# A change to a kernel

A Trainium2 kernel in Tile. Each change is traced through the code before it is run; then its result is given, and at the end why.

## The kernel

This version passes the check below. Parts that the changes do not touch are left out, as marked.

~~~python
from collections import defaultdict
from contextlib import ExitStack
from functools import partial
from types import SimpleNamespace
import concourse.bass as bass
import concourse.tile as tile
from concourse import mybir
from concourse._compat import with_exitstack
F32 = mybir.dt.float32
AF = mybir.ActivationFunctionType
ALU = mybir.AluOpType
AX = mybir.AxisListType
PSUM = bass.MemoryType.PSUM
DRAM = bass.MemoryType.DRAM
P = 128
T = 512
DG = 32
# ... lines 18 to 23 stand in the diff
    nc = tc.nc
    x = a["x"]
    B, C, H, W = x.shape
    L = H * W
    NCH = L // T
    DI = a["mlp_w1T"].shape[1]
    NH = DI // P
    NS = (a["x_wT"].shape[1] - a["dt_wT"].shape[0]) // 2
    NG = NS // SQ
    ND = P // DG
    R = a["dt_wT"].shape[0]
    NX = R + 2 * NS
    KC = a["conv_wT"].shape[0]
    HALO = KC - 1
    WF = W // 2 + 1
# ... lines 39 to 44 stand in the diff
        eng = (nc.sync, nc.scalar)[loads[0] % 2]
        loads[0] += 1
        eng.dma_start(out=t, in_=src)
        return t
    def col(name):
        n = a[name].shape[0] // P
        return const(name, [P, n], a[name].rearrange("(j p) -> p j", p=P))
    w1 = const("w1", [P, DI], a["mlp_w1T"])
    b1 = col("mlp_b1")
    w2 = const("w2", [P, NH, C], a["mlp_w2T"].rearrange("(j p) c -> p j c", p=P))
    b2 = col("mlp_b2")
    win = const("win", [P, 2 * DI], a["in_wT"])
    cb = col("conv_b")
    wx = const("wx", [P, NH, NX], a["x_wT"].rearrange("(j p) r -> p j r", p=P))
    wdt = const("wdt", [R, DI], a["dt_wT"])
    bdt = col("dt_b")
    alog = const("alog", [P, NH * NG * ND], a["alog_q"])
    sel = const("sel", [P, DG], a["c_sel"])
    dvec = col("D")
    wo = const("wo", [P, NH, C], a["out_wT"].rearrange("(j p) c -> p j c", p=P))
    gnw = col("gn_w")
    gnb = col("gn_b")
    ident = const("ident", [P, P], a["c_ident"])
    g0 = const("g0", [P, P], a["c_g0"])
    g1 = const("g1", [P, P], a["c_g1"])
    gam = col("gn_gamma")
    bet = col("gn_beta")
    wagg = const("wagg", [P, 2, C], a["agg_wT"].rearrange("(j p) o -> p j o", p=P))
    bagg = col("agg_b")
    wwg = const("wwg", [P, NF], a["wg_wT"])
    bwg = const("bwg", [P, NF], a["wg_b"].partition_broadcast(P))
    resw = const("resw", [P, 1], a["residual_weight"].partition_broadcast(P))
    eps = cpool.tile([P, 1], F32, tag="eps", name="eps")
    nc.vector.memset(eps, EPS)
    ones = cpool.tile([P, P], F32, tag="ones", name="ones")
    nc.vector.memset(ones, 1.0)
    amat = cpool.tile([P, NH * NG * ND], F32, tag="amat", name="amat")
    nc.scalar.activation(amat, alog, AF.Exp)
    nc.vector.tensor_scalar_mul(amat, amat, -1.0)
    diag = cpool.tile([P, NH, P], F32, tag="diag", name="diag")
    for j in range(NH):
        nc.vector.tensor_scalar_mul(diag[:, j, :], ident, dvec[:, j : j + 1])
    wck = cpool.tile([P, KC, DI], F32, tag="wck", name="wck")
    with tc.tile_pool(name="taps", bufs=1) as taps:
        cwb = taps.tile([P, KC, DI], F32, tag="cwb", name="cwb")
        nc.sync.dma_start(out=cwb, in_=a["conv_wT"].partition_broadcast(P))
        for t in range(KC):
            nc.vector.tensor_mul(wck[:, t, :], win[:, 0:DI], cwb[:, t, :])
    weff0 = cpool.tile([P, C], F32, tag="weff0", name="weff0")
    nc.vector.tensor_scalar_mul(weff0, wagg[:, 0, :], gam[:, 0:1])
    nc.vector.scalar_tensor_tensor(weff0, wagg[:, 1, :], gam[:, 1:2], weff0, ALU.mult, ALU.add)
    bias0 = cpool.tile([P, 1], F32, tag="bias0", name="bias0")
    wts = [cpool.tile([P, NF], F32, tag=f"wts{b}", name=f"wts{b}") for b in range(B)]
# ... lines 98 to 103 stand in the diff
def block0(tc, s):
    nc, B, NCH, NH, NS, NG, ND, R, NX, KC, HALO, C, L, NF, DI = (
        s.nc, s.B, s.NCH, s.NH, s.NS, s.NG, s.ND, s.R, s.NX, s.KC, s.HALO, s.C, s.L, s.NF, s.DI,
    )
    NT = T // P
    with ExitStack() as ctx:
        def pool(name, bufs, **kw):
            return ctx.enter_context(tc.tile_pool(name=name, bufs=bufs, **kw))
        p1 = pool("p1", 1)
        p2 = pool("p2", 2)
# ... lines 114 to 133 stand in the diff
            b, i = divmod(k, NCH)
            d = st[k] = {}
            ps = {}
            def load():
                xt = d["xt"] = p1.tile([P, T], F32, tag="xt", name=f"xt_{k}")
                nc.sync.dma_start(out=xt, in_=s.xflat[b, :, i * T : (i + 1) * T])
            def h1_mm():
                for j in range(NH):
                    ps["h", j] = psum(f"h1_{k}_{j}")
                    nc.tensor.matmul(ps["h", j], s.w1[:, j * P : (j + 1) * P], d["xt"], start=True, stop=True)
            def h1_act():
                d["h1"] = p1.tile([P, NH, T], F32, tag="hd", name=f"h1_{k}")
                for j in range(NH):
                    nc.scalar.activation(d["h1"][:, j, :], ps["h", j], AF.Relu, bias=s.b1[:, j : j + 1])
            def xm_mm():
                ps["xm"] = psum(f"xm_{k}")
                for j in range(NH):
                    nc.tensor.matmul(ps["xm"], s.w2[:, j, :], d["h1"][:, j, :], start=j == 0, stop=j == NH - 1)
            def xm_act():
                xm = d["xm"] = p2.tile([P, HALO + T], F32, tag="xm", name=f"xm_{k}")
                if i == 0:
                    nc.vector.memset(xm[:, 0:HALO], 0.0)
                else:
                    nc.scalar.copy(xm[:, 0:HALO], st[k - 1]["xm"][:, T : T + HALO])
                nc.scalar.activation(xm[:, HALO:], ps["xm"], AF.Identity, bias=s.b2)
            def z_mm():
                for j in range(NH):
                    ps["z", j] = psum(f"z_{k}_{j}")
                    w = s.win[:, DI + j * P : DI + (j + 1) * P]
                    nc.tensor.matmul(ps["z", j], w, d["xm"][:, HALO:], start=True, stop=True)
            def z_act():
                d["zs"] = p2.tile([P, NH, T], F32, tag="zs", name=f"zs_{k}", bufs=3)
                for j in range(NH):
                    nc.scalar.copy(d["zs"][:, j, :], ps["z", j])
            def cv_mm(j):
                ps["cv", j] = psum(f"cv_{k}_{j}")
                for t in range(KC):
                    w = s.wck[:, t, j * P : (j + 1) * P]
                    nc.tensor.matmul(ps["cv", j], w, d["xm"][:, t : t + T], start=t == 0, stop=t == KC - 1)
            def silu_act():
                u = d["u"] = p2.tile([P, NH, T], F32, tag="u", name=f"u_{k}")
                for j in range(NH):
# ... lines 176 to 182 stand in the diff
                    )
            def xd_act():
                xd = d["xd"] = p2.tile([NX, T], F32, tag="xd", name=f"xd_{k}")
                nc.scalar.copy(xd, ps["xd"][0:NX, :])
                bc = d["bc"] = dbc.tile([2, NS, T], F32, tag="bc", name=f"bc_{k}")
                nc.sync.dma_start(out=bc.rearrange("q s t -> (q s) t"), in_=xd[R:NX, :])
            def bc_load():
                for q, tag in enumerate("BC"):
                    t = d[tag] = p2.tile([P, NG - 1 + q, T], F32, tag=f"r{tag}", name=f"r{tag}_{k}")
                    for g in range(1 - q, NG):
                        rows = d["bc"][q, g * SQ : (g + 1) * SQ, :]
                        nc.sync.dma_start(out=t[:, g - 1 + q, :], in_=rows.partition_broadcast(DG))
            def dt_mm():
                for j in range(NH):
                    ps["dt", j] = psum(f"dt_{k}_{j}")
                    nc.tensor.matmul(
                        ps["dt", j], s.wdt[:, j * P : (j + 1) * P], d["xd"][0:R, :], start=True, stop=True
                    )
            def dt_act():
                delta = d["delta"] = p1.tile([P, NH, T], F32, tag="hd", name=f"delta_{k}")
                d["dd"] = dbc.tile([2, DI, T], F32, tag="dd", name=f"dd_{k}")
                for j in range(NH):
                    nc.scalar.activation(delta[:, j, :], ps["dt", j], AF.Softplus, bias=s.bdt[:, j : j + 1])
                for j in range(NH):
                    nc.sync.dma_start(out=d["dd"][0, j * P : (j + 1) * P, :], in_=delta[:, j, :])
            def xd_turn():
                ps["xt"] = turned(f"xdt_{k}")
                for t in range(NT):
                    nc.tensor.transpose(ps["xt"][:, t, 0:NX], d["xd"][:, t * P : (t + 1) * P], s.ident[0:NX, 0:NX])
            def xd_turn_act():
                d["xdt"] = p1.tile([P, NT, NX], F32, tag="xdt", name=f"xdt_{k}")
                nc.scalar.copy(d["xdt"], ps["xt"][:, :, 0:NX])
            def du_turn(h):
                ps["dut"] = turned(f"dut_{k}_{h}")
                for t in range(2):
                    for j in range(NH):
                        at = (2 * h + t) * P
                        nc.tensor.transpose(
                            ps["dut"][:, 2 * t + j, :], d["du"][:, j, at : at + P], s.ident
                        )
            def bt_act(h, n0, n1):
                if h == n0 == 0:
                    d["bt"] = p2.tile([P, NT, NH * ND, DG, SQ], F32, tag="bt", name=f"bt_{k}")
                for n in range(n0, n1):
                    t, q = divmod(n, SQ)
                    src = ps["dut"][:, 2 * t : 2 * t + 2, :].rearrange("p j (g d) -> p (j g) d", d=DG)
                    nc.scalar.activation(
                        d["bt"][:, 2 * h + t, :, :, q], src, AF.Copy, scale=d["xdt"][:, 2 * h + t, R + q : R + q + 1]
                    )
            def du_pool(j):
# ... lines 233 to 235 left out
                nc.gpsimd.tensor_tensor(du, d["delta"][:, j, :], d["u"][:, j, :], ALU.mult)
                nc.sync.dma_start(out=d["dd"][1, j * P : (j + 1) * P, :], in_=du)
            def rep_load(j):
                for q, tag in enumerate(("delta", "du")):
                    t = d[tag, j] = p2.tile([P, ND, T], F32, tag=f"r{tag}", name=f"r{tag}_{k}_{j}")
# ... lines 241 to 243 left out
            return [
                (-9, "pe", load), (-7, "pe", h1_mm), (-6, "act", h1_act), (-5, "pe", xm_mm), (-4, "act", xm_act),
                (-3, "pe", z_mm), (-1, "act", z_act), (0, "pe", partial(cv_mm, 0)), (1, "pe", partial(cv_mm, 1)),
                (2, "act", silu_act), (3, "pe", xd_mm), (4, "act", xd_act), (5, "pe", dt_mm), (5, "pe", xd_turn),
                (5, "act", bc_load), (6, "act", dt_act), (7, "act", xd_turn_act), (7, "pool", partial(du_pool, 0)),
                (7, "pool", partial(du_pool, 1)), (8, "pe", partial(du_turn, 0)), (9, "act", partial(rep_load, 0)),
                (8, "pool", partial(bt_act, 0, 0, 1)), (9, "act", partial(bt_act, 0, 1, 5)),
                (10, "act", partial(bt_act, 0, 5, 8)), (11, "pe", partial(du_turn, 1)),
                (11, "pool", partial(bt_act, 1, 0, 1)), (12, "act", partial(bt_act, 1, 1, 2)),
                (13, "act", partial(bt_act, 1, 2, 5)), (14, "act", partial(bt_act, 1, 5, 8)),
                (16, "pe", partial(rep_load, 1)),
            ]
        def turned(n):
            return pst.tile([P, NT, P], F32, tag="pt", name=f"pt_{n}")
        def norming(k):
            return k >= NCH and 2 <= k % NCH < 2 + NCH // 2
        def place(r, p):
            return (p - r) % ND
        def dbu(u):
# ... lines 263 to 265 left out
            hb = d["hb", j, r] = hpool.tile([P, ND, T], F32, tag="hb", name=f"hb_{k}_{j}_{r}")
            p = 1
            while p < NG:
                m = place(r, p)
                n = min(NG - p, ND - m)
                nc.gpsimd.tensor_tensor(
                    hb[:, p : p + n, :], d["du", j][:, m : m + n, :], d["B"][:, p - 1 : p - 1 + n, :], ALU.mult
                )
                p += n
        def pair(n):
            k, r = divmod(n, NP)
# ... lines 277 to 279 left out
        def dbu_turn(n):
            k, j, r, p = pair(n)
            d = st[k]
            if p == 0:
                b = d["b0"] = psd.tile([P, T], F32, tag="b0", name=f"b0_{k}_{j}_{r}")
# ... lines 285 to 287 left out
        def exps(n):
            k, j, r, p = pair(n)
            d = st[k]
            if p:
                da = psd.tile([P, 2, T], F32, tag="da", name=f"da_{k}_{j}_{r}_{p}")
                d["da", p] = [da[:, 0, :], da[:, 1, :]]
                d["h", j, r] = da
            else:
                d["da", p] = [
                    p2.tile([P, T], F32, tag="da", name=f"da0_{k}_{j}_{r}"),
                    psd.tile([P, T], F32, tag="da1", name=f"da1_{k}_{j}_{r}"),
                ]
            for q in range(2):
                m = place(r, p + q)
                c = (j * NG + p + q) * ND + m
                nc.scalar.activation(d["da", p][q], d["delta", j][:, m, :], AF.Exp, scale=s.amat[:, c : c + 1])
        def scans(n):
# ... lines 305 to 307 left out
            das = d.pop(("da", p))
            ps = d.pop(("h", j, r)) if p else None
            dve = p > 0 and not ((k % 2 or norming(k)) and j == 1 and r == 2)
            last = d["last", j, r, p] = tiny.tile([P, 2], F32, tag=f"st{j}_{r}_{p}", name=f"st_{k}_{j}_{r}_{p}")
            h = ps if dve else p2.tile([P, 2, T], F32, tag="h", name=f"h_{k}_{j}_{r}_{p}")
            for q in range(2):
                b = hb[:, q, :] if p + q else d.pop("b0")
                init = 0.0 if k % NCH == 0 else st[k - 1]["last", j, r, p][:, q : q + 1]
                nc.vector.tensor_tensor_scan(h[:, q, :], das[q], b, init, ALU.mult, ALU.add)
            eng = nc.vector if dve else nc.gpsimd
            eng.tensor_tensor(hb, h, d["C"][:, p : p + 2, :], ALU.mult)
            nc.scalar.copy(last, h[:, :, T - 1])
        def sums(u):
            k, r = divmod(u, NH * NG)
            j, r = divmod(r, NG)
            d = st[k]
            if r == 0:
                y = d["y", j] = psy.tile([P, T], F32, tag="y", name=f"y_{k}_{j}")
                nc.tensor.matmul(y, s.diag[:, j, :], d["u"][:, j, :], start=True, stop=False)
            y = d["y", j]
            for p in range(ND):
                m = place(r, p)
                nc.tensor.matmul(
                    y[m * DG : (m + 1) * DG, :], s.sel, d["hb", j, r][:, p, :], start=False, stop=r == NG - 1
                )
        def post(k):
            b, i = divmod(k, NCH)
            d = st[k]
            def gate(j):
                nc.vector.tensor_mul(d["zs"][:, j, :], d["zs"][:, j, :], d["y", j])
            def o_mm():
                d["po"] = psum(f"o_{k}")
                for j in range(NH):
# ... lines 341 to 348 stand in the diff
            def o_stats():
                nc.vector.bn_stats(stats[b][:, i, :], d["o"])
                st.pop(k - 1, None)
            return [
# ... lines 353 to 479 stand in the diff
            todo[n - 1, "turn"].append(partial(dbu_turn, n))
            todo[n, "scans"].append(partial(scans, n))
            if n % 2 == 0:
                todo[n - 2, "dbu"].append(partial(dbu, n // 2))
            else:
                todo[n + 2, "sums"].append(partial(sums, n // 2))
        slots = [n for n, _ in todo]
        with tc.manual_schedule():
            for n in range(min(slots), max(slots) + 1):
# ... lines 489 to 601 stand in the diff
    p0 = {k[len("L0_conv_"):]: x for k, x in v.items() if k.startswith("L0_conv_")}
    p1 = {k[len("L1_conv_"):]: x for k, x in v.items() if k.startswith("L1_conv_")}
    _, C, H, W = v["x"].shape
    out = {
        "x": v["x"],
        "mlp_w1T": p0["mlp_w1"].T,
        "mlp_w2T": p0["mlp_w2"].T,
        "in_wT": p0["in_proj_w"].T,
        "conv_wT": p0["conv_w"][:, 0, :].T,
        "alog_q": p0["A_log"].reshape(2, 4, 32, 4, 4).transpose(2, 4, 0, 3, 1).reshape(128, 32),
        "x_wT": p0["x_proj_w"].T,
        "dt_wT": p0["dt_proj_w"].T,
        "dt_b": p0["dt_proj_b"],
        "out_wT": p0["out_proj_w"].T,
        "agg_wT": p1["agg_w"].T,
        "wg_wT": p1["wg_w"].T,
        "residual_weight": p1["residual_weight"].reshape(1),
    }
    for k in ("mlp_b1", "mlp_b2", "conv_b", "D", "gn_w", "gn_b"):
        out[k] = p0[k]
    for k in ("gn_gamma", "gn_beta", "agg_b", "wg_b", "filt_w"):
        out[k] = p1[k]
    def groups(n):
        g = np.arange(C) // (C // n)
        return (g[:, None] == g[None, :]) * (n / C)
    def angle(n, rows, cols):
# ... lines 628 to 644 stand in the diff
    return {k: np.ascontiguousarray(x) for k, x in out.items()}
def kernel(**inputs):
    import numpy as _np
    import concourse.bacc as _bacc
    from concourse.bass_utils import run_bass_kernel_spmd as _run
    nc = _bacc.Bacc("TRN2", target_bir_lowering=False, num_devices=1)
    arrays, args = {}, {}
    for name, v in _layout(inputs).items():
        arrays[f"in_{name}"] = v
        args[name] = nc.dram_tensor(f"in_{name}", v.shape, mybir.dt.from_np(v.dtype), kind="ExternalInput").ap()
    shape = arrays["in_x"].shape
    out = nc.dram_tensor("out_0", shape, F32, kind="ExternalOutput").ap()
    with tile.TileContext(nc) as tc:
# ... lines 658 to 660 left out
~~~

## The check

Each version is built for the chip and then run in the instruction-level simulator with its race detector on. The run must end, and the outputs must be finite and agree with the reference within bounds. A version can fail by a data race, a semaphore race, a deadlock, NaN or inf, wrong values, a read of memory that it has not written, or a refusal by the build. The simulator fills memory that was never written with NaN and refuses most reads of bytes that still belong to an earlier tile. Tile gives a tile its slot at its first write; tiles of one tag take their slots in the order in which the code first writes them, while other ready work may be reordered; a deadlock over slots is found when the kernel is built.

## Change 1, to the kernel above

~~~diff
--- before.py
+++ after.py
@@ -18,6 +18,7 @@
 SQ = 4
 NP = 16
 CC = 8
+KEEP = 4
 EPS = 1e-5
 @with_exitstack
 def kernel_body(ctx: ExitStack, tc: tile.TileContext, a: dict, out: bass.AP):
@@ -39,6 +40,8 @@
     NF = a["wg_wT"].shape[1]
     cpool = ctx.enter_context(tc.tile_pool(name="const", bufs=1))
     dpool = ctx.enter_context(tc.tile_pool(name="dram", bufs=1, space=DRAM))
+    spool = ctx.enter_context(tc.tile_pool(name="stats", bufs=2))
+    opool = ctx.enter_context(tc.tile_pool(name="outs", bufs=2, space=DRAM))
     loads = [0]
     def const(name, shape, src):
         t = cpool.tile(shape, F32, tag=name, name=name)
@@ -98,6 +101,7 @@
     x1 = [dpool.tile([C, H, W], F32, tag=f"x1_{b}", name=f"x1_{b}") for b in range(B)]
     x1flat = [t.rearrange("c h w -> c (h w)") for t in x1]
     xflat = x.rearrange("b c h w -> b c (h w)")
+    stats, outs = {}, {}
     shared = SimpleNamespace(**{k: v for k, v in locals().items() if k not in ("ctx", "tc")})
     block0(tc, shared)
     block1(tc, shared)
@@ -114,20 +118,20 @@
         hpool = pool("hb", 4)
         tiny = pool("tiny", 2)
         dbc = pool("dbc", 2, space=DRAM)
-        dob = pool("dob", 2, space=DRAM)
         psp = pool("psp", 2, space=PSUM)
         psy = pool("psy", 1, space=PSUM)
         pst = pool("pst", 1, space=PSUM)
         psd = pool("psd", 1, space=PSUM)
         def psum(n):
             return psp.tile([P, T], F32, tag="pp", name=f"pp_{n}")
+        def turn_bank(n):
+            return pst.tile([P, T], F32, tag="pt", name=f"pt_{n}")
         pb0 = psum("bias0")
         for j in range(2):
             nc.tensor.matmul(pb0[:, 0:1], s.wagg[:, j, :], s.bet[:, j : j + 1], start=j == 0, stop=j == 1)
         nc.vector.tensor_add(s.bias0, pb0[:, 0:1], s.bagg)
         st = {}
-        stats = {}
-        outs = {}
+        stats, outs = s.stats, s.outs
         def replicated(ap):
             return ap.rearrange("d (o t) -> d o t", o=1).to_broadcast([DG, SQ, T])
         def pre(k):
@@ -176,7 +180,7 @@
                     nc.scalar.activation(u[:, j, :], ps["cv", j], AF.Silu, bias=s.cb[:, j : j + 1])
                 nc.scalar.activation(d["zs"], d["zs"], AF.Silu)
             def xd_mm():
-                ps["xd"] = pst.tile([P, T], F32, tag="pt", name=f"pt_xd_{k}")
+                ps["xd"] = turn_bank(f"xd_{k}")
                 for j in range(NH):
                     nc.tensor.matmul(
                         ps["xd"][0:NX, :], s.wx[:, j, :], d["u"][:, j, :], start=j == 0, stop=j == NH - 1
@@ -341,8 +345,8 @@
                     nc.tensor.matmul(d["po"], s.wo[:, j, :], d["zs"][:, j, :], start=j == 0, stop=j == NH - 1)
             def o_act():
                 if i == 0:
-                    stats[b] = tiny.tile([P, NCH, 6], F32, tag="stats", name=f"stats_{b}")
-                    outs[b] = dob.tile([C, L], F32, tag="ob", name=f"ob_{b}")
+                    stats[b] = s.spool.tile([P, NCH, 6], F32, tag="stats", name=f"stats_{b}")
+                    outs[b] = s.opool.tile([C, L], F32, tag="ob", name=f"ob_{b}")
                 d["o"] = p2.tile([P, T], F32, tag="o", name=f"o_{k}", bufs=3)
                 nc.scalar.copy(d["o"], d["po"])
                 nc.sync.dma_start(out=outs[b][:, i * T : (i + 1) * T], in_=d["o"])
@@ -353,127 +357,23 @@
                 (26, "dve", partial(gate, 0)), (34, "dve", partial(gate, 1)), (36, "pe", o_mm), (37, "act", o_act),
                 (50, "dve", o_stats),
             ]
-        def group_norm(b, mat, which, stat, at, then):
-            g = {}
-            def small(n, m=1):
-                g[n] = tiny.tile([P, m], F32, tag=n, name=f"{n}_{which}_{b}")
-                return g[n]
-            def aggregate():
-                nc.vector.bn_aggr(small("mv", 2), stat().rearrange("p n q -> p (n q)"))
-            def mean_mm():
-                ps = g["ps"] = psum(f"gm_{which}_{b}")
-                nc.tensor.matmul(ps[:, 0:1], mat, g["mv"][:, 0:1], start=True, stop=True)
-            def spread_act():
-                mv = g["mv"]
-                nc.scalar.copy(small("mean"), g["ps"][:, 0:1])
-                q = small("q")
-                nc.scalar.activation(q, mv[:, 0:1], AF.Square, scale=-1.0, bias=g["mean"])
-                nc.scalar.activation(q, q, AF.Identity, bias=mv[:, 1:2])
-            def var_mm():
-                ps = g["ps"] = psum(f"gv_{which}_{b}")
-                nc.tensor.matmul(ps[:, 0:1], mat, g["q"], start=True, stop=True)
-            def root_act():
-                nc.scalar.activation(small("rstd"), g["ps"][:, 0:1], AF.Sqrt, bias=s.eps)
-            def invert():
-                nc.vector.reciprocal(g["rstd"], g["rstd"])
-                then(g["mean"], g["rstd"])
-            return [
-                (at, "dve", aggregate), (at, "end", mean_mm), (at + 1, "act", spread_act), (at + 3, "pe", var_mm),
-                (at + 3, "act", root_act), (at + 3, "dve", invert),
-            ]
-        def finish(b):
-            g = {}
-            def start(mean, rstd):
-                for n in ("scale", "bias"):
-                    g[n] = tiny.tile([P, 1], F32, tag=n, name=f"{n}_{b}")
-                nc.scalar.activation(g["scale"], s.gnw, AF.Identity, scale=rstd)
-                nc.scalar.activation(g["bias"], mean, AF.Identity, scale=g["scale"])
-                nc.scalar.activation(g["bias"], g["bias"], AF.Identity, scale=-1.0, bias=s.gnb)
-                g["stat"] = tiny.tile([P, NCH, 6], F32, tag="stats1", name=f"stats1_{b}")
-            def norm_load(i):
-                xr = g["x", i] = p2.tile([P, T], F32, tag="xr", name=f"xr_{b}_{i}")
-                o = g["o", i] = p2.tile([P, T], F32, tag="o", name=f"of_{b}_{i}", bufs=3)
-                nc.sync.dma_start(out=xr, in_=s.xflat[b, :, i * T : (i + 1) * T])
-                nc.sync.dma_start(out=o, in_=outs[b][:, i * T : (i + 1) * T])
-            def norm_act(i):
-                g["n", i] = psum(f"n_{b}_{i}")
-                nc.scalar.activation(g["n", i], g["o", i], AF.Silu, bias=g["bias"], scale=g["scale"])
-            def norm_dve(i):
-                o = g.pop(("o", i))
-                nc.vector.tensor_add(o, g.pop(("n", i)), g.pop(("x", i)))
-                nc.vector.bn_stats(g["stat"][:, i, :], o)
-                nc.sync.dma_start(out=s.x1flat[b][:, i * T : (i + 1) * T], in_=o)
-            def middle(mean, rstd):
-                g["mean"] = mean
-                g["weff"] = tiny.tile([P, C], F32, tag="weff", name=f"weff_{b}")
-                nc.scalar.activation(g["weff"], s.weff0, AF.Identity, scale=rstd)
-                g["acc"] = tiny.tile([P, NCH], F32, tag="acc", name=f"acc_{b}")
-            def bias_mm():
-                g["ps"] = psum(f"bv_{b}")
-                nc.tensor.matmul(g["ps"][:, 0:1], g["weff"], g["mean"], start=True, stop=True)
-            def bias_act():
-                g["bv"] = tiny.tile([P, 1], F32, tag="bv", name=f"bv_{b}")
-                nc.scalar.activation(g["bv"], g["ps"][:, 0:1], AF.Identity, scale=-1.0, bias=s.bias0)
-            def agg_load(i):
-                x1 = g["x1", i] = p2.tile([P, T], F32, tag="xr", name=f"x1_{b}_{i}")
-                nc.sync.dma_start(out=x1, in_=s.x1flat[b][:, i * T : (i + 1) * T])
-            def agg_mm(i):
-                ps = g["pa", i] = psum(f"agg_{b}_{i}")
-                nc.tensor.matmul(ps, g["weff"], g.pop(("x1", i)), start=True, stop=True)
-            def agg_act(i):
-                ps = g.pop(("pa", i))
-                nc.scalar.activation(ps, ps, AF.Relu, bias=g["bv"], accum_out=g["acc"][:, i : i + 1])
-            def pool_dve():
-                g["pooled"] = tiny.tile([P, 1], F32, tag="pooled", name=f"pooled_{b}")
-                nc.vector.reduce_sum(g["pooled"], g["acc"], axis=AX.X)
-            def pool_act():
-                g["pbc"] = tiny.tile([P, P], F32, tag="pbc", name=f"pbc_{b}")
-                nc.scalar.activation(g["pbc"], s.ones, AF.Identity, scale=g["pooled"])
-            def logits_mm():
-                g["ps"] = psum(f"lg_{b}")
-                nc.tensor.matmul(g["ps"][:, 0:NF], g["pbc"], s.wwg, start=True, stop=True)
-            def logits_dve():
-                lg = g["lg"] = tiny.tile([P, NF], F32, tag="lg", name=f"lg_{b}")
-                mx = g["mx"] = tiny.tile([P, 1], F32, tag="mx", name=f"mx_{b}")
-                nc.vector.scalar_tensor_tensor(lg, g["ps"][:, 0:NF], 1.0 / L, s.bwg, ALU.mult, ALU.add)
-                nc.vector.reduce_max(mx, lg, axis=AX.X)
-            def softmax_act():
-                mx, lg = g["mx"], g["lg"]
-                nc.scalar.mul(mx, mx, -1.0)
-                total = g["total"] = tiny.tile([P, 1], F32, tag="total", name=f"total_{b}")
-                nc.scalar.activation(lg, lg, AF.Exp, bias=mx, accum_out=total)
-            def softmax_dve():
-                nc.vector.reciprocal(g["total"], g["total"])
-            def weights_act():
-                nc.scalar.activation(s.wts[b], g["lg"], AF.Identity, scale=g["total"])
-            todo = group_norm(b, s.g0, 0, lambda: stats[b], NP + 7, start)
-            for i in range(NCH):
-                c = (2 + i // 2) * NP
-                r = i % 2
-                todo += [
-                    (c - 3 + r, "pe", partial(norm_load, i)), (c + 2, "act", partial(norm_act, i)),
-                    (c + 3, "dve", partial(norm_dve, i)),
-                ]
-            c += NP
-            todo += group_norm(b, s.g1, 1, lambda: g["stat"], c - 8, middle)
-            todo += [(c - 4, "pe", bias_mm), (c - 4, "act", bias_act)]
-            for i in range(NCH):
-                todo += [
-                    (c + 4, "dve", partial(agg_load, i)), (c + 7, "pe", partial(agg_mm, i)),
-                    (c + 8, "act", partial(agg_act, i)),
-                ]
-                c += NP * (i % 2)
-            return todo + [
-                (c, "dve", pool_dve), (c + 1, "act", pool_act), (c + 4, "pe", logits_mm), (c + 4, "dve", logits_dve),
-                (c + 5, "act", softmax_act), (c + 6, "dve", softmax_dve), (c + 7, "act", weights_act),
-            ]
         n_chunks = B * NCH
         todo = defaultdict(list)
         for k in range(n_chunks):
             for at, phase, f in pre(k) + post(k):
                 todo[at + (k - 1) * NP, phase].append(f)
-        for b in range(B):
-            for at, phase, f in finish(b):
+        io = SimpleNamespace(big=p2, bufs=3, small=tiny, psum=psum)
+        def norm(i):
+            c = (2 + i // 2) * NP
+            return c - 3 + i % 2, c + 2, c + 3
+        def agg(i):
+            c = (2 + NCH // 2 + i // 2) * NP
+            if c < NCH * NP:
+                return c + 4, c + 7, c + 8, None
+            c = i * NP
+            return c + 9, c + 15, c + 15, turn_bank
+        for b in range(B - 1):
+            for at, phase, f in finish(s, io, b, NP + 7, norm, agg):
                 todo[at + (b + 1) * NCH * NP, phase].append(f)
         for n in range(n_chunks * NP):
             todo[n - 1, "exps"].append(partial(exps, n))
@@ -489,113 +389,307 @@
                 for phase in ("turn", "sums", "pe", "exps", "act", "pool", "dbu", "gate", "scans", "dve", "end"):
                     for f in todo[n, phase]:
                         f()
+def group_norm(s, io, b, mat, which, stat, at, then):
+    nc = s.nc
+    g = {}
+    def small(n, m=1):
+        g[n] = io.small.tile([P, m], F32, tag=n, name=f"{n}_{which}_{b}")
+        return g[n]
+    def aggregate():
+        nc.vector.bn_aggr(small("mv", 2), stat().rearrange("p n q -> p (n q)"))
+    def mean_mm():
+        ps = g["ps"] = io.psum(f"gm_{which}_{b}")
+        nc.tensor.matmul(ps[:, 0:1], mat, g["mv"][:, 0:1], start=True, stop=True)
+    def spread_act():
+        mv = g["mv"]
+        nc.scalar.copy(small("mean"), g["ps"][:, 0:1])
+        q = small("q")
+        nc.scalar.activation(q, mv[:, 0:1], AF.Square, scale=-1.0, bias=g["mean"])
+        nc.scalar.activation(q, q, AF.Identity, bias=mv[:, 1:2])
+    def var_mm():
+        ps = g["ps"] = io.psum(f"gv_{which}_{b}")
+        nc.tensor.matmul(ps[:, 0:1], mat, g["q"], start=True, stop=True)
+    def root_act():
+        nc.scalar.activation(small("rstd"), g["ps"][:, 0:1], AF.Sqrt, bias=s.eps)
+    def invert():
+        nc.vector.reciprocal(g["rstd"], g["rstd"])
+        then(g["mean"], g["rstd"])
+    return [
+        (at, "dve", aggregate), (at, "end", mean_mm), (at + 1, "act", spread_act), (at + 3, "pe", var_mm),
+        (at + 3, "act", root_act), (at + 3, "dve", invert),
+    ]
+def finish(s, io, b, first, norm, agg):
+    nc, NCH, C, L, NF = s.nc, s.NCH, s.C, s.L, s.NF
+    stats, outs = s.stats, s.outs
+    g = {}
+    def start(mean, rstd):
+        for n in ("scale", "bias"):
+            g[n] = io.small.tile([P, 1], F32, tag=n, name=f"{n}_{b}")
+        nc.scalar.activation(g["scale"], s.gnw, AF.Identity, scale=rstd)
+        nc.scalar.activation(g["bias"], mean, AF.Identity, scale=g["scale"])
+        nc.scalar.activation(g["bias"], g["bias"], AF.Identity, scale=-1.0, bias=s.gnb)
+        g["stat"] = io.small.tile([P, NCH, 6], F32, tag="stats1", name=f"stats1_{b}")
+    def norm_load(i):
+        xr = g["x", i] = io.big.tile([P, T], F32, tag="xr", name=f"xr_{b}_{i}")
+        o = g["o", i] = io.big.tile([P, T], F32, tag="o", name=f"of_{b}_{i}", bufs=io.bufs)
+        nc.sync.dma_start(out=xr, in_=s.xflat[b, :, i * T : (i + 1) * T])
+        nc.sync.dma_start(out=o, in_=outs[b][:, i * T : (i + 1) * T])
+    def norm_act(i):
+        g["n", i] = io.psum(f"n_{b}_{i}")
+        nc.scalar.activation(g["n", i], g["o", i], AF.Silu, bias=g["bias"], scale=g["scale"])
+    def norm_dve(i):
+        o = g.pop(("o", i))
+        nc.vector.tensor_add(o, g.pop(("n", i)), g.pop(("x", i)))
+        nc.vector.bn_stats(g["stat"][:, i, :], o)
+        nc.sync.dma_start(out=s.x1flat[b][:, i * T : (i + 1) * T], in_=o)
+    def middle(mean, rstd):
+        g["mean"] = mean
+        g["weff"] = io.small.tile([P, C], F32, tag="weff", name=f"weff_{b}")
+        nc.scalar.activation(g["weff"], s.weff0, AF.Identity, scale=rstd)
+        g["acc"] = io.small.tile([P, NCH], F32, tag="acc", name=f"acc_{b}")
+    def bias_mm():
+        g["ps"] = io.psum(f"bv_{b}")
+        nc.tensor.matmul(g["ps"][:, 0:1], g["weff"], g["mean"], start=True, stop=True)
+    def bias_act():
+        g["bv"] = io.small.tile([P, 1], F32, tag="bv", name=f"bv_{b}")
+        nc.scalar.activation(g["bv"], g["ps"][:, 0:1], AF.Identity, scale=-1.0, bias=s.bias0)
+    def agg_load(i):
+        x1 = g["x1", i] = io.big.tile([P, T], F32, tag="xr", name=f"x1_{b}_{i}")
+        nc.sync.dma_start(out=x1, in_=s.x1flat[b][:, i * T : (i + 1) * T])
+    def agg_mm(i, home):
+        ps = g["pa", i] = (home or io.psum)(f"agg_{b}_{i}")
+        nc.tensor.matmul(ps, g["weff"], g.pop(("x1", i)), start=True, stop=True)
+    def agg_act(i):
+        ps = g.pop(("pa", i))
+        nc.scalar.activation(ps, ps, AF.Relu, bias=g["bv"], accum_out=g["acc"][:, i : i + 1])
+    def pool_dve():
+        g["pooled"] = io.small.tile([P, 1], F32, tag="pooled", name=f"pooled_{b}")
+        nc.vector.reduce_sum(g["pooled"], g["acc"], axis=AX.X)
+    def pool_act():
+        g["pbc"] = io.small.tile([P, P], F32, tag="pbc", name=f"pbc_{b}")
+        nc.scalar.activation(g["pbc"], s.ones, AF.Identity, scale=g["pooled"])
+    def logits_mm():
+        g["ps"] = io.psum(f"lg_{b}")
+        nc.tensor.matmul(g["ps"][:, 0:NF], g["pbc"], s.wwg, start=True, stop=True)
+    def logits_dve():
+        lg = g["lg"] = io.small.tile([P, NF], F32, tag="lg", name=f"lg_{b}")
+        mx = g["mx"] = io.small.tile([P, 1], F32, tag="mx", name=f"mx_{b}")
+        nc.vector.scalar_tensor_tensor(lg, g["ps"][:, 0:NF], 1.0 / L, s.bwg, ALU.mult, ALU.add)
+        nc.vector.reduce_max(mx, lg, axis=AX.X)
+    def softmax_act():
+        mx, lg = g["mx"], g["lg"]
+        nc.scalar.mul(mx, mx, -1.0)
+        total = g["total"] = io.small.tile([P, 1], F32, tag="total", name=f"total_{b}")
+        nc.scalar.activation(lg, lg, AF.Exp, bias=mx, accum_out=total)
+    def softmax_dve():
+        nc.vector.reciprocal(g["total"], g["total"])
+    def weights_act():
+        nc.scalar.activation(s.wts[b], g["lg"], AF.Identity, scale=g["total"])
+    todo = group_norm(s, io, b, s.g0, 0, lambda: stats[b], first, start)
+    for i in range(NCH):
+        at = norm(i)
+        todo += [
+            (at[0], "pe", partial(norm_load, i)), (at[1], "act", partial(norm_act, i)),
+            (at[2], "dve", partial(norm_dve, i)),
+        ]
+    c = at[2] + 5
+    todo += group_norm(s, io, b, s.g1, 1, lambda: g["stat"], c, middle)
+    todo += [(c + 4, "pe", bias_mm), (c + 4, "act", bias_act)]
+    for i in range(NCH):
+        at = agg(i)
+        todo += [
+            (at[0], "dve", partial(agg_load, i)), (at[1], "pe", partial(agg_mm, i, at[3])),
+            (at[2], "act", partial(agg_act, i)),
+        ]
+    c = at[2] + 1
+    return todo + [
+        (c, "dve", pool_dve), (c + 1, "act", pool_act), (c + 4, "pe", logits_mm), (c + 4, "dve", logits_dve),
+        (c + 5, "act", softmax_act), (c + 6, "dve", softmax_dve), (c + 7, "act", weights_act),
+    ]
 def block1(tc, s):
-    nc, B, C, H, W, WF, NF = s.nc, s.B, s.C, s.H, s.W, s.WF, s.NF
+    nc, B, C, H, W, WF, NF, NCH = s.nc, s.B, s.C, s.H, s.W, s.WF, s.NF, s.NCH
+    HH = H // 2
     filt = s.a["filt_w"].rearrange("f c h w q -> h f c (w q)")
     with ExitStack() as ctx:
         def pool(name, bufs, **kw):
             return ctx.enter_context(tc.tile_pool(name=name, bufs=bufs, **kw))
         p1 = pool("fc", 1)
         p2 = pool("f2", 2)
-        p3 = pool("f3", 3)
         psa = pool("psa", 2, space=PSUM)
         psx = pool("psx", 2, space=PSUM)
-        psz = pool("psz", 2, space=PSUM)
-        pso = pool("pso", 2, space=PSUM)
+        psr = pool("psr", 1, space=PSUM)
+        psz = pool("psz", 1, space=PSUM)
+        pso = pool("pso", 1, space=PSUM)
+        psf = pool("psf", 1, space=PSUM)
         def const(name, shape):
             t = p1.tile(shape, F32, tag=name, name=name)
             nc.sync.dma_start(out=t, in_=s.a[name])
             return t
-        fh = const("c_fh", [H, 2 * H])
+        fh = const("c_fh", [H, 2 * WF])
         fwr = const("c_fwr", [W, 2 * WF])
         fwi = const("c_fwi", [W, 2 * WF])
         ihc = const("c_ihc", [H, H])
         ihs = const("c_ihs", [H, H])
         iw = const("c_iw", [W, W])
-        def load(c0):
-            ft = p2.tile([H, NF, CC, 2 * WF], F32, tag="ft", name=f"ft_{c0}")
+        small = pool("small", 1)
+        io = SimpleNamespace(
+            big=pool("big", 4), bufs=4, small=small, psum=lambda n: psf.tile([P, T], F32, tag="pf", name=f"pf_{n}")
+        )
+        t1 = 8 + NCH + 14
+        todo = defaultdict(list)
+        steps = finish(s, io, B - 1, 0, lambda i: (5 + i, 8 + i, 8 + i), lambda i: (t1 + i - 3, t1 + i, t1 + i, None))
+        for at, phase, f in steps:
+            todo[at, phase].append(f)
+        spare = max(at for at, _ in todo) // 3 + 2
+        groups = list(range(0, C, CC))
+        wait = groups[: -(-spare // (B - 1))]
+        rest = groups[len(wait) :]
+        kept, late = wait[-KEEP + 1 :], wait[: -KEEP + 1]
+        units = [(c0, b) for c0 in wait for b in range(B - 1)] + [(c0, B - 1) for c0 in kept]
+        for n, c0 in enumerate(rest):
+            units += [(c0, b) for b in range(B)]
+            for c1 in late[n * len(late) // len(rest) : (n + 1) * len(late) // len(rest)]:
+                units.append((c1, B - 1))
+        N = len(units)
+        u = [SimpleNamespace() for _ in units]
+        fts = {}
+        def load_filter(c0, n):
+            ft = fts[c0] = p2.tile([H, NF, CC, 2 * WF], F32, tag="ft", name=f"ft_{n}", bufs=KEEP)
             for f in range(NF):
                 nc.sync.dma_start(out=ft[:, f], in_=filt[:, f, c0 : c0 + CC, :])
-            return ft
-        def load_x(c0, b):
-            xt = p3.tile([H, CC, W], F32, tag="xt1", name=f"xt1_{c0}_{b}", bufs=4)
-            nc.sync.dma_start(out=xt, in_=s.x1[b][c0 : c0 + CC].rearrange("c h w -> h c w"))
-            return xt
-        def forward(c0, b, ft, xt):
-            n = f"{c0}_{b}"
-            wb = p2.tile([H, CC, 2 * WF], F32, tag="wb", name=f"wb_{n}")
-            nc.vector.tensor_scalar_mul(wb, ft[:, 0], s.wts[b][0:H, 0:1])
-            for f in range(1, NF):
-                nc.vector.scalar_tensor_tensor(wb, ft[:, f], s.wts[b][0:H, f : f + 1], wb, ALU.mult, ALU.add)
-            xs = p2.tile([H, CC, 2, WF], F32, tag="xs", name=f"xs_{n}")
-            for m in range(0, CC, 2):
-                pa = psa.tile([W, 2, 2 * H], F32, tag="pa", name=f"pa_{n}_{m}")
-                for q in range(2):
-                    nc.tensor.matmul(pa[:, q, :], xt[:, m + q, :], fh, start=True, stop=True)
-                sa = p3.tile([W, 2, 2 * H], F32, tag="sa", name=f"sa_{n}_{m}")
-                nc.scalar.copy(sa, pa)
-                px = psx.tile([H, 2, 2 * WF], F32, tag="px", name=f"px_{n}_{m}")
-                for q in range(2):
-                    nc.tensor.matmul(px[:, q, :], sa[:, q, 0:H], fwr, start=True, stop=False)
-                    nc.tensor.matmul(px[:, q, :], sa[:, q, H:], fwi, start=False, stop=True)
-                nc.scalar.copy(xs[:, m : m + 2].rearrange("h c q k -> h c (q k)"), px)
-            return wb, xs
-        def multiply(c0, b, wb, xs):
-            n = f"{c0}_{b}"
-            def t(tag, k=WF):
-                return p2.tile([H, CC, k], F32, tag=tag, name=f"{tag}_{n}")
-            wv = wb.rearrange("h c (k q) -> h c k q", q=2)
-            wre, wim = wv[:, :, :, 0], wv[:, :, :, 1]
-            sq = p2.tile([H, CC, 2, WF], F32, tag="sq", name=f"sq_{n}")
-            nc.scalar.activation(sq, xs, AF.Square)
-            re, im = t("re"), t("im")
-            nc.gpsimd.tensor_tensor(re, sq[:, :, 0, :], sq[:, :, 1, :], ALU.subtract)
-            nc.vector.scalar_tensor_tensor(im, xs[:, :, 0, :], 2.0, xs[:, :, 1, :], ALU.mult, ALU.mult)
-            rr, ii, ri, ir = t("rr"), t("ii"), t("ri"), t("ir")
-            nc.gpsimd.tensor_tensor(rr, re, wre, ALU.mult)
-            nc.vector.tensor_tensor(ii, im, wim, ALU.mult)
-            nc.gpsimd.tensor_tensor(ri, re, wim, ALU.mult)
-            nc.vector.tensor_tensor(ir, im, wre, ALU.mult)
-            y1, y2 = t("y1", W), t("y2", W)
-            nc.vector.tensor_tensor(y1[:, :, 0:WF], rr, ii, ALU.subtract)
-            nc.gpsimd.tensor_tensor(y1[:, :, WF:], ri[:, :, 1 : WF - 1], ir[:, :, 1 : WF - 1], ALU.add)
-            nc.vector.tensor_tensor(y2[:, :, 0:WF], ri, ir, ALU.add)
-            nc.gpsimd.tensor_tensor(y2[:, :, WF:], ii[:, :, 1 : WF - 1], rr[:, :, 1 : WF - 1], ALU.subtract)
-            return y1, y2
-        def inverse(c0, b, xt, y1, y2):
-            n = f"{c0}_{b}"
-            ot = p2.tile([H, CC, W], F32, tag="ot", name=f"ot_{n}")
-            for m in range(0, CC, 4):
-                pz = psz.tile([W, 4, H], F32, tag="pz", name=f"pz_{n}_{m}")
-                for q in range(4):
-                    nc.tensor.matmul(pz[:, q, :], y1[:, m + q, :], ihc, start=True, stop=False)
-                    nc.tensor.matmul(pz[:, q, :], y2[:, m + q, :], ihs, start=False, stop=True)
-                sz = p3.tile([W, 4, H], F32, tag="sz", name=f"sz_{n}_{m}")
-                nc.scalar.copy(sz, pz)
-                po = pso.tile([H, 4, W], F32, tag="po", name=f"po_{n}_{m}")
-                for q in range(4):
-                    nc.tensor.matmul(po[:, q, :], sz[:, q, :], iw, start=True, stop=True)
-                nc.vector.scalar_tensor_tensor(
-                    ot[:, m : m + 4], xt[:, m : m + 4], s.resw[0:H], po, ALU.mult, ALU.add
+        def load(n):
+            if n >= N:
+                return
+            c0, b = units[n]
+            u[n].xt = p2.tile([H, CC, W], F32, tag="xt1", name=f"xt1_{n}", bufs=5)
+            nc.sync.dma_start(out=u[n].xt, in_=s.x1[b][c0 : c0 + CC].rearrange("c h w -> h c w"))
+        def filters(n):
+            if n >= N:
+                return
+            c0, b = units[n]
+            if c0 not in fts:
+                load_filter(c0, n)
+            if n + 1 == N or units[n + 1][0] != c0:
+                u[n].ft = fts[c0] if b < B - 1 and c0 in kept else fts.pop(c0)
+            else:
+                u[n].ft = fts[c0]
+        def term(n, f):
+            if n < N:
+                if f == 0:
+                    u[n].terms = []
+                    t = u[n].wb = p2.tile([H, CC, 2 * WF], F32, tag="wb", name=f"wb_{n}")
+                else:
+                    t = p2.tile([H, CC, 2 * WF], F32, tag="term", name=f"term_{n}_{f}", bufs=3)
+                    u[n].terms.append(t)
+                w = s.wts[units[n][1]][0:H, f : f + 1]
+                nc.scalar.activation(t, u[n].ft[:, f], AF.Copy, scale=w)
+        def mix(n):
+            if n < N:
+                for t in u[n].terms:
+                    nc.gpsimd.tensor_tensor(u[n].wb, u[n].wb, t, ALU.add)
+        blocks = [(0, 3), (3, 3), (6, 2)]
+        def over_h(n, i):
+            m, k = blocks[i]
+            pa = psa.tile([W, 3, 2, WF], F32, tag="pa", name=f"pa_{n}_{i}")
+            for q in range(k):
+                nc.tensor.matmul(
+                    pa[:, q].rearrange("w r k -> w (r k)"), u[n].xt[:, m + q, :], fh, start=True, stop=True
                 )
-            nc.sync.dma_start(out=s.out[b, c0 : c0 + CC].rearrange("c h w -> h c w"), in_=ot)
-        units = [(c0, b) for c0 in range(0, C, CC) for b in range(B)]
-        fts = {0: load(0)}
-        xts = {units[0]: load_x(*units[0])}
-        spectra = {}
-        for n in range(len(units) + 1):
-            if n + 1 < len(units):
-                c0, b = units[n + 1]
-                if c0 not in fts:
-                    fts[c0] = load(c0)
-                xts[c0, b] = load_x(c0, b)
-            if n < len(units):
-                c0, b = units[n]
-                spectra[c0, b] = forward(c0, b, fts[c0], xts[c0, b])
-            if n:
-                u = units[n - 1]
-                y1, y2 = multiply(*u, *spectra.pop(u))
-                inverse(*u, xts.pop(u), y1, y2)
+            sa = u[n].sa = p2.tile([W, 3, 2, H], F32, tag="sa", name=f"sa_{n}_{i}")
+            nc.scalar.copy(sa[:, 0:k, :, 0:HH], pa[:, 0:k, :, 0:HH])
+            nc.vector.tensor_copy(sa[:, 0:k, 0, HH:], pa[:, 0:k, 0, 1:])
+            nc.vector.tensor_scalar_mul(sa[:, 0:k, 1, HH:], pa[:, 0:k, 1, 1:], -1.0)
+        def over_w(n, i):
+            m, k = blocks[i]
+            sa = u[n].sa
+            px = u[n].px = psx.tile([H, 3, 2, WF], F32, tag="px", name=f"px_{n}_{i}")
+            for q in range(k):
+                o = px[:, q].rearrange("h r k -> h (r k)")
+                nc.tensor.matmul(o, sa[:, q, 0, :], fwr, start=True, stop=False)
+                nc.tensor.matmul(o, sa[:, q, 1, :], fwi, start=False, stop=True)
+            sq = u[n].sq = psr.tile([H, 2, 3, WF], F32, tag="sq", name=f"sq_{n}_{i}")
+            xs = u[n].xs = p2.tile([H, 2, 3, WF], F32, tag="xs", name=f"xs_{n}_{i}")
+            nc.vector.tensor_scalar_mul(xs[:, 1, 0:k], px[:, 0:k, 1], 2.0)
+            nc.scalar.activation(xs[:, 0, 0:k], px[:, 0:k, 0], AF.Square)
+            nc.scalar.activation(px[:, 0:k, 1], px[:, 0:k, 1], AF.Square)
+            nc.vector.tensor_tensor(sq[:, 1, 0:k], px[:, 0:k, 0], xs[:, 1, 0:k], ALU.mult)
+        def products(n, i):
+            m, k = blocks[i]
+            px, sq, xs = u[n].px, u[n].sq, u[n].xs
+            if i == 0:
+                u[n].p = [p2.tile([H, 2, CC, WF], F32, tag=f"pr{q}", name=f"pr{q}_{n}") for q in range(2)]
+            nc.vector.tensor_tensor(sq[:, 0, 0:k], xs[:, 0, 0:k], px[:, 0:k, 1], ALU.subtract)
+            wv = u[n].wb.rearrange("h c (k q) -> h q c k", q=2)
+            for q in range(2):
+                w = wv[:, q : q + 1, m : m + k, :].to_broadcast([H, 2, k, WF])
+                nc.vector.tensor_tensor(u[n].p[q][:, :, m : m + k, :], sq[:, :, 0:k], w, ALU.mult)
+        def sums(n):
+            y1, y2 = u[n].y = [p2.tile([H, CC, W], F32, tag=f"y{q}", name=f"y{q}_{n}") for q in range(2)]
+            pr, pi = u[n].p
+            nc.gpsimd.tensor_tensor(y1[:, :, 0:WF], pr[:, 0], pi[:, 1], ALU.subtract)
+            nc.gpsimd.tensor_tensor(y2[:, :, 0:WF], pi[:, 0], pr[:, 1], ALU.add)
+        def copies(n):
+            y1, y2 = u[n].y
+            nc.scalar.activation(y2[:, :, WF:], y1[:, :, 1 : WF - 1], AF.Copy, scale=-1.0)
+            nc.scalar.copy(y1[:, :, WF:], y2[:, :, 1 : WF - 1])
+        def back_h(n, i):
+            y1, y2 = u[n].y
+            pz = psz.tile([W, 4, H], F32, tag="pz", name=f"pz_{n}_{i}")
+            for q in range(4):
+                nc.tensor.matmul(pz[:, q, :], y1[:, 4 * i + q, :], ihc, start=True, stop=False)
+                nc.tensor.matmul(pz[:, q, :], y2[:, 4 * i + q, :], ihs, start=False, stop=True)
+            u[n].sz = p2.tile([W, 4, H], F32, tag="sz", name=f"sz_{n}_{i}")
+            nc.vector.tensor_copy(u[n].sz, pz)
+        def back_w(n, i):
+            c0, b = units[n]
+            if i == 0:
+                u[n].ot = p2.tile([H, CC, W], F32, tag="ot", name=f"ot_{n}")
+            po = pso.tile([H, 4, W], F32, tag="po", name=f"po_{n}_{i}")
+            for q in range(4):
+                nc.tensor.matmul(po[:, q, :], u[n].sz[:, q, :], iw, start=True, stop=True)
+            at = slice(4 * i, 4 * i + 4)
+            nc.vector.scalar_tensor_tensor(
+                u[n].ot[:, at], u[n].xt[:, at], s.resw[0:H], po, ALU.mult, ALU.add
+            )
+            if i == 1:
+                nc.sync.dma_start(out=s.out[b, c0 : c0 + CC].rearrange("c h w -> h c w"), in_=u[n].ot)
+        with tc.manual_schedule():
+            load(0)
+            filters(0)
+            for f in range(NF):
+                term(0, f)
+            mix(0)
+            for n in range(N + 2):
+                fwd, inv = n < N, 0 <= n - 2
+                load(n + 1)
+                filters(n + 1)
+                term(n + 1, 0)
+                term(n + 1, 1)
+                if 0 < n <= N:
+                    sums(n - 1)
+                for i in range(3):
+                    if fwd:
+                        over_h(n, i)
+                        if i:
+                            products(n, i - 1)
+                    if inv and i != 1:
+                        back_h(n - 2, i // 2)
+                    if inv and i == 1:
+                        back_w(n - 2, 0)
+                    if fwd:
+                        over_w(n, i)
+                    if i < 2:
+                        term(n + 1, 2 + i)
+                    if i == 1 and 0 < n <= N:
+                        copies(n - 1)
+                    for phase in ("pe", "act", "dve", "end"):
+                        for f in todo[3 * n + i, phase]:
+                            f()
+                mix(n + 1)
+                if inv:
+                    back_w(n - 2, 1)
+                if fwd:
+                    products(n, 2)
 def _layout(inputs):
     import numpy as np
     v = {k: np.asarray(x) for k, x in inputs.items()}
@@ -628,17 +722,20 @@
         return 2 * np.pi * ((np.asarray(rows)[:, None] * np.asarray(cols)[None, :]) % n) / n
     h, w, k = np.arange(H), np.arange(W), np.arange(W // 2 + 1)
     ah, aw, ai = angle(H, h, h), angle(W, w, k), angle(W, k, w)
+    half = np.concatenate([h[: H // 2 + 1], H + h[: H // 2 + 1]])
+    rows = np.concatenate([h[: H // 2], h[: H // 2 - 1 : -1]])
+    out["filt_w"] = out["filt_w"][:, :, rows]
     twice = np.where((k == 0) | (k == W // 2), 1.0, 2.0)[:, None]
     consts = {
         "c_ident": np.eye(C),
         "c_sel": np.repeat(np.eye(32), 4, axis=0),
         "c_g0": groups(4),
         "c_g1": groups(16),
-        "c_fh": np.concatenate([np.cos(ah), -np.sin(ah)], 1) / np.sqrt(H),
+        "c_fh": np.concatenate([np.cos(ah), -np.sin(ah)], 1)[:, half] / np.sqrt(H),
         "c_fwr": np.concatenate([np.cos(aw), -np.sin(aw)], 1) / np.sqrt(W),
         "c_fwi": np.concatenate([np.sin(aw), np.cos(aw)], 1) / np.sqrt(W),
-        "c_ihc": np.cos(ah) / np.sqrt(H),
-        "c_ihs": -np.sin(ah) / np.sqrt(H),
+        "c_ihc": np.cos(ah)[rows] / np.sqrt(H),
+        "c_ihs": -np.sin(ah)[rows] / np.sqrt(H),
         "c_iw": np.concatenate([twice * np.cos(ai), -2.0 * np.sin(ai[1:-1])], 0) / np.sqrt(W),
     }
     out |= {k: np.asarray(x, np.float32) for k, x in consts.items()}
~~~

### Trace

1. The hunks in order.
 - `KEEP = 4` is new. Pools `spool` (SBUF, 2) and `opool` (DRAM, 2) open in `kernel_body`, and the dicts `stats, outs` move there.
 - In block0, `dob` goes and `turn_bank` names tag `pt`. `finish` and `group_norm` become module functions taking `io`. Block0 runs `finish` for b < B-1, with four aggregations routed to `pt`.
 - Block1 is rewritten: new PSUM pools, the last batch's `finish` interleaved, a half-size H transform with mirrored rows, reordered units, and filter mixing on ACT and Pool.
 - `_layout` changes `c_fh`, `c_ihc`, `c_ihs` and the row order of `filt_w`.

2. Sizes. H and B are not printed. The old `pa` `[W, 2, 2 * H]` and `pz` `[W, 4, H]` fill one 2 KiB bank exactly at H=W=128, and blocks of 3 fit that: 3·2·65·4 = 1560 B, while 4 would need 2080 B. So H=128, WF=65, NCH=32 are taken. NF is 4 by `term(n + 1, 2 + i)`. DI=256 follows from `alog_q`.

3. Does block0's `finish` keep its old slots? For norm i=31, c=272 and at[2]=275, so the second group norm starts at 280; the old value was 288-8=280. For agg i<28, c=(18+i//2)*16 gives +4, +7, +8 as before. i=28..31 take 457/463, 473/479, 489/495, 505/511. Pool then runs at 512 and weights at 519. `bias_act` at 284 precedes every aggregation.

4. Is `pt` (one buffer) free at slot 15 mod 16? Its users are `xd_mm` 3 to `xd_act` 4, `xd_turn` 5 to 7, `du_turn` 8 to 10, and `du_turn` 11 to `bt_act` at 14. The new matmul is in "pe" at 15 and its activation in "act" at 15. The next user is at 19. The window is clear.

5. Tag `xr`, two buffers: i=20,21 load at 452 and are consumed at 455; i=28 loads at 457 and is consumed at 463; i=22,23 load at 468. The last pair, i=26,27, loads at 500 and is used at 503, then i=31 loads at 505. At most two are live. Tag `pp` at 516: `o_mm` and `logits_mm` hold both buffers, logits is released in "dve" 4 and o in "act" 5. `dt_mm` at 5 can wait on `o_act`, which waits on nothing from `dt_mm`. No cycle.

6. Do `stats[B-1]` and `outs[B-1]` survive block0? They come from `s.spool` and `s.opool`, entered on the outer `ctx`, and the dicts reach block1 through `shared`. The last `o_stats` sits inside block0's slot range. The bytes are written and still owned.

7. Block1's finish slots: aggregate 0, invert 3 (which calls `start`), loads 5+i, norm 8+i to 39, second norm 44 to 47, bias 48. t1 = 8+32+14 = 54, so agg runs 54..85, pool 86, logits 90, weights 93. Single bank `pf`: mean 0 to 1, var 3, norms allocate in act and end in dve of one slot, aggs pe to act, logits pe to dve. They never overlap. Tag `o`, four buffers: load 3 at slot 8 is the fourth live tile, and `norm_dve(0)` follows before load 4. Small tags with one buffer (`mean`, `rstd`, `q`) are rewritten only at 44 and later.

8. Does any unit read `wts[B-1]` too early? spare = 93//3+2 = 33. With B=4, wait has 11 groups, hence 33 units of b<3, and the first b=3 unit is 33. Its terms are emitted in iteration n=32, whereas `weights_act` is at slot 93, n=31. `load(33)` also comes at n=32, after the x1 stores by slot 39. Totals: 33+3+20+8 = 64 = 16·4, with late split 0,1,3,4,6,8. With B of 2 or 3, `wait` would swallow all 16 groups and late units would vanish. B is in no printed line; this stays a residual risk.

9. Filters with four buffers: kept are groups 8, 9, 10. Earlier groups pop at their b=2 unit. Unit 33 finds `fts[64]` (group 8) and pops it, then 34 and 35 follow. Group 11's tile is asked for at n=35, with the non-kept slot free. Neither free-list nor cyclic assignment blocks.

10. Other lifetimes in iteration n: xt1 holds n-2..n+1, four of five. wb holds n and n+1. `pr` for n-1 is read by `sums(n - 1)` before the next one. y of n-2 is read while y of n-1 is written, and y of n-3 ended. Three `term` tiles end at `mix`. `sq` (one bank) is consumed by `products(n, i-1)` before `over_w(n, i)` writes it, and `u[n].px` is replaced only afterwards.

11. PSUM banks: psa 2, psx 2, psr, psz, pso, psf 1 each: 8. SBUF: ft 66560, xt1 20480, wb 8320, term 12480, sa 6144, xs 3136, pr 16640, y 16384, sz 4096, ot 8192, big 16384, constants 3168, small about 2400: about 184300. cpool is about 16200 and stats 1536. Total near 202000 against about 212800 (about 208 KiB). It fits with about 10 KB over.

12. Forward values. `half` picks cos 0..64 and -sin 0..64. `rows` is 0..63, then 127..64. Position 64+j is frequency -(j+1), so real `pa[..., 1:]` and negated imaginary are right, row 64 (the Nyquist row, sine zero) included. `filt_w`, `c_ihc` and `c_ihs` take the same `rows` on the contracted axis.

13. Squaring: `xs[:, 1]` reads the imaginary part before ACT squares it in place; Tile tracks that write after read. sq1 = re·2im and sq0 = re²-im². The products give y1 = re·wre-im·wim and y2 = re·wim+im·wre. `copies` puts -y1 inner into y2 and y2 inner into y1, equal to the old `ii - rr` and `ri + ir`. For k=2 only 0:k is read.

14. Legality: each VectorE operation has at most one PSUM tensor input, as the Trainium skill's PSUM page requires. The PSUM writes are fp32. Pool operations (`mix`, `sums`) are SBUF only. The broadcast `w` merges to two free dimensions. Cross-engine use of `pa` and `px` in one bank is ordered by Tile. Accumulation groups in a bank run one after another, each closed before the next start, so cleared bits do no harm.

15. Weighing: no fault follows from the printed lines. The riskiest access is the read of `wts[B-1]` by `term(33, 0)`, closed by `spare = max(at for at, _ in todo) // 3 + 2` for B=4. The forecast is a pass, with the unseen B as the main doubt.

Verdict before the run: it passes the check (chance of passing: 82 in 100).

### Result

The version passed the check. It also gave the right result on a Trainium2 chip.

## Why change 1 passed

A near version deadlocked:

~~~text
DeadlockException: Deadlock detected!
Tile of_3_3_49545 (needed by I-49547, InstDMACopy from kernel.py::436) is waiting for a slot of tag 'o' of pool 'big' (bufs=3); all of that tag's slots are held by of_3_0_49409, of_3_1_49468, of_3_2_49509.
If the tiles on a line above must be live at the same time, raise bufs= for their tag or give some of them another tag.
  line 754, in kernel: with tile.TileContext(nc) as tc:
~~~

From that version to this one:

~~~diff
--- before.py
+++ after.py
@@ -363,5 +363,5 @@
             for at, phase, f in pre(k) + post(k):
                 todo[at + (k - 1) * NP, phase].append(f)
-        io = SimpleNamespace(big=p2, small=tiny, psum=psum)
+        io = SimpleNamespace(big=p2, bufs=3, small=tiny, psum=psum)
         def norm(i):
             c = (2 + i // 2) * NP
@@ -432,5 +432,5 @@
     def norm_load(i):
         xr = g["x", i] = io.big.tile([P, T], F32, tag="xr", name=f"xr_{b}_{i}")
-        o = g["o", i] = io.big.tile([P, T], F32, tag="o", name=f"of_{b}_{i}", bufs=3)
+        o = g["o", i] = io.big.tile([P, T], F32, tag="o", name=f"of_{b}_{i}", bufs=io.bufs)
         nc.sync.dma_start(out=xr, in_=s.xflat[b, :, i * T : (i + 1) * T])
         nc.sync.dma_start(out=o, in_=outs[b][:, i * T : (i + 1) * T])
@@ -534,5 +534,5 @@
         small = pool("small", 1)
         io = SimpleNamespace(
-            big=pool("big", 4), small=small, psum=lambda n: psf.tile([P, T], F32, tag="pf", name=f"pf_{n}")
+            big=pool("big", 4), bufs=4, small=small, psum=lambda n: psf.tile([P, T], F32, tag="pf", name=f"pf_{n}")
         )
         t1 = 8 + NCH + 14
~~~

The weakest place is tag `o` in block1's interleaved `finish`. The schedule `(5 + i, 8 + i, 8 + i)` places `norm_load(3)` in "pe" of slot 8, ahead of `norm_act(0)` ("act") and `norm_dve(0)` ("dve") of the same slot. The `o` tiles 0, 1 and 2 are still held, so four must be live.

The near version wrote `bufs=3` inside `norm_load`, which overrode the 4 of `pool("big", 4)`. Its message says exactly this: `of_3_3` waits while `of_3_0`, `of_3_1` and `of_3_2` hold all slots. The likely cycle, whose other half the message does not print, is that slot 0 is released only after the store to `s.x1flat` at the end of `norm_dve(0)`. That store is issued on `nc.sync`, behind the waiting load on the same queue.

Here `bufs=io.bufs` with `bufs=4` gives load 3 its own slot, and load 4 comes in slot 9, after `norm_dve(0)` and its store are issued. `xr` already had four, from the pool. Block0 keeps `bufs=3`. The rule comes from the message: tiles that must be live together need that many slots.

The trace in hindsight. The forecast was right. Step 7 decided it: it counted load 3 as the fourth live `o` tile and placed `norm_dve(0)` before load 4. It did not name the store queued on `nc.sync` behind the load, which is the likely reason three slots lock.

The recount agrees: second norm at 44, weights at 93, `spare` 33, 64 units, eight PSUM banks, about 202000 bytes.

Steps 2 and 8 rested on unprinted shapes. The near version's tile name `of_3_3`, with b = B-1 = 3, settles B=4 and with it the doubt left in step 8. H and NF stay inferred, though the pass agrees with them.

To carry over. When work is moved into a hand-ordered schedule with prefetch, count the live tiles of each tag at the load that precedes the first release, reading any per-tile `bufs=` that overrides the pool. Check also whether the releasing store sits behind that load on the same DMA queue.
